# A change to a kernel

A Trainium2 kernel in raw Bass. Each change is traced through the code before it is run; then its result is given, and at the end why.

## The inputs

From the reference program:

~~~python
kernel_name = 'mk_decoder_postln_d1_seqx_r8_951b7f'
~~~

The reference program's inputs, by name, type and shape:

~~~text
x: float32 [32, 64, 256]
ctx_512: float32 [32, 64, 64]
L0_attn_Wq: float32 [256, 256]
L0_attn_Wk: float32 [256, 256]
L0_attn_Wv: float32 [256, 256]
L0_attn_Wg: float32 [256, 256]
L0_attn_Wp: float32 [256, 256]
L0_xattn_Wq: float32 [2048, 256]
L0_xattn_w_kc_q: float32 [16, 128, 192]
L0_xattn_w_kc_kv: float32 [16, 128, 64]
L0_xattn_W_qr: float32 [16, 192, 64]
L0_xattn_W_kr: float32 [16, 64, 64]
L0_xattn_Wo: float32 [256, 2048]
L0_ffn_gate_weight: float32 [32, 256]
L0_ffn_gate_up_proj: float32 [32, 192, 256]
L0_ffn_down_proj: float32 [32, 256, 96]
L0_ffn_layer_alpha: float32 []
~~~

## The kernel

This version passes the check below. Parts that the changes do not touch are left out, as marked.

~~~python
from contextlib import ExitStack
import numpy as np
import concourse.bass as bass
from concourse import mybir
F32 = mybir.dt.float32
F32R = mybir.dt.float32r
I32 = mybir.dt.int32
ALU = mybir.AluOpType
ACT = mybir.ActivationFunctionType
AX = mybir.AxisListType.X
P = 128
D = 256
KC = D // P
SEQ = 64
TOKENS = 32 * SEQ
TILES = 4
BT = TILES * P
BLOCKS = TOKENS // BT
SEQS = BT // SEQ
PAIRS = 8
DC = 64
DQ = 192
HALF = DQ // 2
EXPERTS = 32
# ... lines 25 to 27 left out
GROUP = 4
ROWS = GROUP * INTER // P
SHARE = INTER // ROWS
GROUPS = EXPERTS // GROUP
GW = GROUP * INTER
LN_EPS = 1e-5
RMS_EPS = float(np.finfo(np.float32).eps)
RSQRT_SEED = 1597463007.0
def build(nc, a, out, c_dram):
    ctx = ExitStack()
    sb = lambda stack, name, shape, dt=F32: stack.enter_context(nc.sbuf_tensor(name, shape, dt))
    sem = lambda name: ctx.enter_context(nc.semaphore(name))
    x2T_all = sb(ctx, "x2T_all", [P, KC, TOKENS])
    c_all = sb(ctx, "c_all", [P, BLOCKS * TILES, EXPERTS])
    ident = sb(ctx, "ident", [P, P])
    att = ExitStack()
    w_hi = sb(att, "w_hi", [P, 4, KC, D], F32R)
# ... lines 45 to 51 stand in the diff
    wp = sb(att, "wp", [P, KC, D])
    xb = sb(att, "xb", [P, TILES, D])
    xn = sb(att, "xn", [P, TILES, D])
    xT_hi = sb(att, "xT_hi", [P, KC, BT], F32R)
    xT_lo = sb(att, "xT_lo", [P, KC, BT], F32R)
    st = sb(att, "st", [P, BT])
# ... lines 58 to 69 stand in the diff
    rev_index = sb(att, "rev_index", [P, EXPERTS])
    alpha = sb(att, "alpha", [P, 1])
    small = sb(att, "small", [P, 160])
    stats = sb(att, "stats", [P, TILES, 6])
    rt = sb(att, "rt", [P, 4, TILES, EXPERTS])
    top = sb(att, "top", [P, TILES, TOPK])
    rs = sb(att, "rs", [P, 8, TILES])
# ... lines 77 to 83 left out
    qT, kT, gT = qkgv[:, 0:2], qkgv[:, 2:4], qkgv[:, 4:6]
    v = qkgv[:, 6:8].rearrange("p a (t d) -> p (a t) d", d=D)
    e = prod[:, 0:4, :].rearrange("p (k a) n -> p k (a n)", k=2)
    flat = roped[:, :, :, :].rearrange("p a b n -> p (a b n)")
# ... lines 88 to 100 stand in the diff
    f_hi = sb(ffn, "f_hi", [P, 2, KC * 2 * GW + ROWS * D], F32R)
    f_lo = sb(ffn, "f_lo", [P, 2, KC * 2 * GW + ROWS * D], F32R)
    cT = sb(ffn, "cT", [P, TOKENS])
    cb = sb(ffn, "cb", [P, 2, TOKENS])
    y_hi = sb(ffn, "y_hi", [P, KC, TOKENS], F32R)
    y_lo = sb(ffn, "y_lo", [P, KC, TOKENS], F32R)
    sg = sb(ffn, "sg", [P, 2, BT])
    su = sb(ffn, "su", [P, 2, BT])
    hc = sb(ffn, "hc", [P, 2, BT])
    h_hi = sb(ffn, "h_hi", [P, 3, BT], F32R)
    h_lo = sb(ffn, "h_lo", [P, 3, BT], F32R)
    res = sb(ffn, "res", [P, BLOCKS, TILES, D])
    fst = sb(ffn, "fst", [P, TILES, 6])
    fsm = sb(ffn, "fsm", [P, 24])
    fscale = sb(ffn, "fscale", [P, BLOCKS, 2, TILES])
# ... lines 116 to 122 left out
        return w[:, o:o + P]
    def down(w, j, m):
        o = GU + j * D + m * P
        return w[:, o:o + P]
# ... lines 127 to 132 stand in the diff
    s_raw0 = [sem(f"raw_w{c}_loaded") for c in "qkvg"]
    s_const, s_raw1, s_raw2, s_raw3 = map(sem, ("const_loaded", "raw_a_loaded", "raw_m_loaded", "raw_u_loaded"))
    s_whi, s_wlo = sem("w_hi_ready"), sem("w_lo_ready")
    s_zero = sem("zeros_ready")
    s_aps, s_ahi, s_alo = sem("a_in_psum"), sem("a_hi_ready"), sem("a_lo_ready")
    s_mps, s_m = sem("m_in_psum"), sem("m_ready")
# ... lines 139 to 155 left out
    s_q, s_rp, s_rope = sem("q_big_in_psum"), sem("rope_products_ready"), sem("roped_ready")
    s_qr, s_lq = sem("latent_q_in_psum"), sem("latent_q_ready")
# ... lines 158 to 161 left out
    s_x2t, s_x2T = sem("x2T_in_psum"), sem("x2T_ready")
    s_lg = sem("logits_in_psum")
    s_lsub, s_lexp, s_c = sem("logits_shifted"), sem("logits_exp_ready"), sem("routing_ready")
# ... lines 165 to 178 left out
    class Own:
        def __init__(self, eng, s):
            self.eng, self.s, self.n = eng, s, 0
        def step(self, ins):
            ins.then_inc(self.s, 1)
# ... lines 184 to 191 left out
    def split_matmuls(pe, dst, l_hi, l_lo, r_hi, r_lo, first, last, check=False):
        pe.matmul(dst, l_hi, r_hi, start=first, stop=False, skip_group_check=check)
        pe.matmul(dst, l_hi, r_lo, start=False, stop=False, skip_group_check=check)
        return pe.matmul(dst, l_lo, r_hi, start=False, stop=last, skip_group_check=check)
# ... lines 196 to 218 left out
    C_BANKS = (6, 7, 5, 4)
    def turn_c(pe, n):
# ... lines 221 to 224 left out
        for t in range(TILES):
            src = rt[:, 3, t, :] if n == LAST else c_all[:, TILES * n + t, :]
            mm = pe.transpose(ps[0:EXPERTS, C_BANKS[n], t * P:(t + 1) * P], src, ident[:])
        mm.then_inc(s_ctp, 1)
    def cT_out(act, n):
        act.wait_ge(s_q, 24 * BLOCKS)
        act.wait_ge(s_ctp, n + 1)
        act.activation(cT[0:EXPERTS, cols(n)], ps[0:EXPERTS, C_BANKS[n], :], ACT.Copy).then_inc(s_cT, 1)
    def y_hi_out(act, n):
        src = x2T[:] if n == LAST else x2T_all[:, :, cols(n)]
        if n == LAST:
            act.wait_ge(s_x2T, 4 * BLOCKS)
# ... lines 237 to 239 left out
        act.activation(y_hi[:, :, cols(n)], src, ACT.Copy).then_inc(s_yhi, 1)
    def y_lo_out(pool, n):
        src = x2T[:] if n == LAST else x2T_all[:, :, cols(n)]
        pool.wait_ge(s_yhi, n + 1)
        pool.tensor_tensor(y_lo[:, :, cols(n)], src, y_hi[:, :, cols(n)].bitcast(F32), ALU.subtract).then_inc(s_ylo, 1)
    def f_hi_out(act, w, part):
        s = slice(part * 768, (part + 1) * 768)
        act.activation(f_hi[:, w, s], f_raw[:, w, s], ACT.Copy).then_inc(s_fhi, 1)
# ... lines 248 to 252 left out
    def f_lo_part(dve, w, g, part):
        dve.wait_ge(s_fhi, g * 3 + part // 2 + 1)
        s = slice(part * 384, (part + 1) * 384)
        ins = dve.tensor_tensor(f_lo[:, w, s], f_raw[:, w, s], f_hi[:, w, s].bitcast(F32), ALU.subtract)
        if part == F_PARTS - 1:
            ins.then_inc(s_flo, 1)
# ... lines 259 to 273 left out
    def ffn_scalar(act, x2T_out):
        def body(it, first, last):
            base = it * STEPS
            def hi(k):
# ... lines 278 to 280 left out
                act.activation(h_hi[:, k % 3], hc[:, k % 2], ACT.Copy).then_inc(s_hhi, 1)
            for k in range(STEPS):
# ... lines 283 to 285 left out
                act.activation(sg[:, k % 2], bank(2 * (k % 2)), ACT.Silu).then_inc(s_sg, 1)
# ... lines 287 to 291 left out
                if first and k == LOGITS_STEP:
                    act.wait_ge(s_lsub, BLOCKS)
# ... lines 294 to 325 left out
    def ffn_sync(sp, keep_x2):
# ... lines 327 to 329 left out
        def load_c(w, g, n):
            rows = c_dram[g, :, cols(n)].unsqueeze(1).broadcast_to((GROUP, SHARE, BT))
            sp.dma_start(cb[:, w, cols(n)], rows).then_inc(s_cb[w][n], 16)
        def store_c(n):
            sp.wait_ge(s_cT, n + 1)
            sp.dma_start(c_dram.rearrange("g e t -> (g e) t")[:, cols(n)], cT[0:EXPERTS, cols(n)]).then_inc(s_cdram, 16)
# ... lines 336 to 338 left out
        sp.wait_ge(s_qr, PAIRS * BLOCKS)
# ... lines 340 to 355 left out
        for n in range(BLOCKS):
            sp.wait_ge(s_res, TILES * (n + 1) - 2 * (n == LAST))
# ... lines 358 to 361 left out
    def ffn_vector(dve, own, shift_logits, route):
        dve.sem_inc(s_acc, 1)
        def final_norm(n, part):
# ... lines 365 to 370 left out
            else:
# ... lines 372 to 377 left out
                dve.scalar_tensor_tensor(out=fscale[:, n, 1], in0=fmv[:, :, 0], scalar=-1.0, in1=fscale[:, n, 0],
                                         op0=ALU.mult, op1=ALU.mult).then_inc(s_scale, 1)
                dve.wait_ge(s_scale, n + 1)
        def body(it, first, last):
# ... lines 382 to 384 left out
            def accumulate(nb):
# ... lines 386 to 390 left out
                dve.tensor_tensor(acc[:, :, cols(n)], acc[:, :, cols(n)], ps[:, 6:8, :], ALU.add).then_inc(s_acc, 1)
            for k in range(STEPS):
# ... lines 393 to 397 left out
                dve.tensor_tensor(su[:, k % 2], sg[:, k % 2], bank(2 * (k % 2) + 1), ALU.mult).then_inc(s_su, 1)
# ... lines 399 to 403 left out
                dve.tensor_tensor(hc[:, k % 2], su[:, k % 2], cb[:, w, cols(n)], ALU.mult).then_inc(s_hc, 1)
# ... lines 405 to 418 left out
            if last:
# ... lines 420 to 426 left out
                for t in (2, 3):
                    dve.tensor_scalar(res[:, LAST, t], y[:, t], fmv[:, t, 0:1], fscale[:, LAST, 0, t:t + 1],
                                      ALU.subtract, ALU.mult).then_inc(s_res_end, 1)
        over_groups(dve, body)
    def ffn_tensor(pe, turn_x2, logits):
        def body(it, first, last):
            base = it * STEPS
            def up(k):
# ... lines 435 to 447 left out
                for gu, s in ((0, s_g), (1, s_up)):
                    for kc in range(KC):
                        mm = split_matmuls(pe, bank(f + gu), gate_up(f_hi[:, w], kc, gu, j), gate_up(f_lo[:, w], kc, gu, j),
                                           y_hi[:, kc, cols(n)], y_lo[:, kc, cols(n)], kc == 0, kc == KC - 1)
                    mm.then_inc(s, 1)
            def dn(k):
                w, n, j = place(k)
                pe.wait_ge(s_hlo, base + k + 1)
                if first and k == 0:
                    pe.wait_ge(s_r2, 4 * BLOCKS)
                    pe.wait_ge(s_x2T, 4 * BLOCKS)
                if j == 0:
                    pe.wait_ge(s_acc, it * NB + k // ROWS + 1)
                for m in range(KC):
                    mm = split_matmuls(pe, bank(6 + m), down(f_hi[:, w], j, m), down(f_lo[:, w], j, m),
                                       h_hi[:, k % 3], h_lo[:, k % 3], j == 0, j == ROWS - 1)
                mm.then_inc(s_d, 1)
            def turn_out(n):
                pe.wait_ge(s_acc, GROUPS * BLOCKS - BLOCKS + n + 2)
                if n == 1:
                    pe.wait_ge(s_res, TILES)
# ... lines 469 to 471 left out
                for t in range(TILES):
                    for m in range(KC):
                        c = n * BT + t * P
                        mm = pe.transpose(ps[:, f + t // 2, (t % 2) * D + m * P:(t % 2) * D + (m + 1) * P],
                                          acc[:, m, c:c + P], ident[:])
                mm.then_inc(s_ft, 1)
            for k in range(STEPS):
# ... lines 479 to 481 left out
                if first and k == X2_STEP:
                    pe.wait_ge(s_x2T, 4 * BLOCKS - 2)
                    turn_x2(LAST, 2, 7)
                    pe.wait_ge(s_ct, 8 * BLOCKS)
                    turn_x2(LAST, 3, 5)
                if first and k == LOGITS_STEP:
                    logits(LAST, LAST_LOGITS)
# ... lines 489 to 501 left out
    LAST = BLOCKS - 1
# ... lines 503 to 512 left out
    def _(sp):
        def load_x(b):
            sp.dma_start(xb[:], a["x"][b]).then_inc(s_xb, 16)
        def load_kv(b):
            for h in range(2):
                sp.dma_start(kv[64 * h:64 * h + 64, :, :], a["ctx_512"][b]).then_inc(s_kv, 16)
        load_x(0)
# ... lines 520 to 534 stand in the diff
        sp.dma_start(raw_kcq, a["L0_xattn_w_kc_q"]).then_inc(s_raw1, 16)
        sp.dma_start(raw_wq, a["L0_xattn_Wq"]).then_inc(s_raw1, 16)
        sp.wait_ge(s_wlo, 4)
        sp.dma_start(raw_kv, a["L0_xattn_w_kc_kv"]).then_inc(s_raw3, 16)
# ... lines 539 to 545 stand in the diff
            sp.dma_start(x2T_all[:, :, bass.ts(b, BT)], x2T[:]).then_inc(s_kept, 16)
        def keep_c(b):
            sp.wait_ge(s_c, b + 1)
            sp.dma_start(c_all[:, bass.ts(b, TILES), :], rt[:, 3, :, :]).then_inc(s_kept, 16)
# ... lines 550 to 560 left out
            keep_c(b)
        next_kv(LAST - 1)
        keep_x2(LAST - 1)
        keep_c(LAST - 1)
# ... lines 565 to 574 stand in the diff
            for lo, src in ((0, 32), (32, 0)):
                sink = ropek[:, 1, lo:lo + 32].unsqueeze(1).broadcast_to((P, SEQS, 32))
                pool.tensor_tensor(kt[:, :, lo:lo + 32], kv[:, :, src:src + 32], sink, ALU.mult).then_inc(s_kprod, 1)
            pool.wait_ge(s_kprod, 3 * b + 2)
            pool.tensor_tensor(kv[:], kv[:], cosk, ALU.mult).then_inc(s_kprod, 1)
        def diagonal(b):
            pool.wait_ge(s_kprod, 3 * b + 3)
            for h in range(2):
                r = slice(64 * h, 64 * h + 64)
# ... lines 584 to 587 left out
        def linear(b):
            rope_kv(b)
            diagonal(b)
        def pairs(b, later, following):
# ... lines 592 to 598 stand in the diff
                    pool.tensor_tensor(roped[:, p % 2, k], prod[:, 2 * k], prod[:, 2 * k + 1], ALU.add)\
                        .then_inc(s_rope, 1)
        def cross(b, following):
            if following:
# ... lines 603 to 613 left out
    def _(act):
        def squares(b):
            act.wait_ge(s_xb, 16 * b + 16)
            for t in range(TILES):
                act.activation(xn[:, t], xb[:, t], ACT.Square, accum_out=ss[:, t:t + 1]).then_inc(s_ss, 1)
        def xT_hi_out(b, m, s_in, s_done):
            act.wait_ge(s_in, 2 * b + m + 1)
            act.activation(xT_hi[:, m], bank((6, 7)[m]), ACT.Copy).then_inc(s_done, 1)
# ... lines 622 to 633 stand in the diff
                .then_inc(s_bdT, 1)
        def a_hi_out(k):
            p, kc = k // KC, k % KC
            act.wait_ge(s_aps, k + 1)
            act.activation(a_hi[:, kc, p, :], ps[:, k % 4, 0:384], ACT.Copy).then_inc(s_ahi, 1)
        def linear(b):
            squares(b)
            def w_hi_out(i):
                act.wait_ge(s_raw0[i], 16)
                act.activation(w_hi[:, i], raw_w[i], ACT.Copy).then_inc(s_whi, 1)
            w_hi_out(0)
            xT_hi_out(b, 0, s_xt, s_xthi)
            xT_hi_out(b, 1, s_xt, s_xthi)
            for i in range(1, 4):
# ... lines 648 to 656 stand in the diff
                a_hi_out(k)
            tanh(b, 6)
            tanh(b, 7)
            for k in range(4, 16):
                a_hi_out(k)
            for i in range(PAIRS // 2):
                act.wait_ge(s_ups, i + 1)
                act.activation(u_w[:, 2 * i:2 * i + 2, :], bank(4 + i % 2).rearrange("p (r d) -> p r d", d=D), ACT.Copy)\
                    .then_inc(s_u, 1)
            xT_hi_out(b, 0, s_x1t, s_x1hi)
            xT_hi_out(b, 1, s_x1t, s_x1hi)
            bdT_out(b, 0)
            bdT_out(b, 1)
        def pairs(b, later, following):
            act.wait_ge(s_x1, 4 * b + 4)
            if later:
                x2T_out(b - 1, 2, 6)
            else:
# ... lines 675 to 683 stand in the diff
                if following and p == 1:
                    act.wait_ge(s_x1c, b + 1)
                    squares(b + 1)
        def cross(b, following):
# ... lines 688 to 693 left out
            def turned(t):
                act.wait_ge(s_tp, 4 * b + t + 1)
                act.activation(at[:, t % 2], ps[:, 2:4, :].rearrange("p k (r s) -> p (k r) s", s=P), ACT.Copy)\
                    .then_inc(s_at, 1)
            def context(t):
                for h in range(2):
                    act.wait_ge(s_av, 8 * b + 2 * t + h + 1)
                    act.activation(ct[:, :, 64 * h:64 * h + 64], bank(4 + h).rearrange("p (r s) -> p r s", s=SEQ),
                                   ACT.Copy).then_inc(s_ct, 1)
            xout = lambda t: x2T_out(b, t, 5 if following else 7)
# ... lines 704 to 759 left out
    def _(dve):
# ... lines 761 to 778 left out
        def rms(b):
# ... lines 780 to 784 left out
            for t in range(TILES):
                dve.tensor_scalar(xn[:, t], xb[:, t], nt[:, 1, t:t + 1], None, ALU.mult).then_inc(s_xn, 1)
        def xT_lo_out(b, m, s_in, s_done):
            dve.wait_ge(s_in, 2 * b + m + 1)
            dve.tensor_tensor(xT_lo[:, m], bank(6 + m), xT_hi[:, m].bitcast(F32), ALU.subtract).then_inc(s_done, 1)
        def silu(b, i):
            dve.wait_ge(s_th, 8 * b + i + 1)
            dst = qkgv[:, (0, 1, 2, 3, 6, 7)[i]]
            dve.scalar_tensor_tensor(out=dst, in0=dst, scalar=1.0, in1=bank(6 + i % 2), op0=ALU.add, op1=ALU.mult)\
                .then_inc(s_pa, 1)
        def masked(b):
            dve.wait_ge(s_st, b + 1)
            dve.tensor_tensor(st[:].rearrange("p (t n) -> p t n", n=P), bank(6).rearrange("p (t n) -> p t n", n=P),
                              mask[:].unsqueeze(1).broadcast_to((P, TILES, P)), ALU.mult).then_inc(s_sm, 1)
        def gated(b, m):
            dve.wait_ge(s_ot, 2 * b + m + 1)
            dve.scalar_tensor_tensor(out=gT[:, m], in0=gT[:, m], scalar=1.0, in1=bank((7, 6)[m]),
                                     op0=ALU.add, op1=ALU.mult).then_inc(s_og, 1)
        def residual1(b, i):
            dve.wait_ge(s_y, 2 * b + i + 1)
            dve.scalar_tensor_tensor(
                out=xn[:, 2 * i:2 * i + 2], in0=bank(7 - i).rearrange("p (t n) -> p t n", n=D), scalar=1.0 / 16,
                in1=xb[:, 2 * i:2 * i + 2], op0=ALU.mult, op1=ALU.add).then_inc(s_r1, 1)
        def norm1(b):
            dve.wait_ge(s_r1, 2 * b + 2)
            own.need()
            norm_rows(xn, 0, TILES, s_x1)
        def a_lo_out(k):
            p, kc = k // KC, k % KC
            dve.wait_ge(s_ahi, k + 1)
            dve.tensor_tensor(a_lo[:, kc, p, :], ps[:, k % 4, 0:384], a_hi[:, kc, p, :].bitcast(F32), ALU.subtract)\
                .then_inc(s_alo, 1)
        def linear(b):
            rms(b)
            def w_lo_out(i):
                dve.wait_ge(s_whi, i + 1)
                dve.tensor_tensor(w_lo[:, i], raw_w[i], w_hi[:, i].bitcast(F32), ALU.subtract).then_inc(s_wlo, 1)
# ... lines 822 to 841 left out
            xT_lo_out(b, 0, s_x1hi, s_x1lo)
            xT_lo_out(b, 1, s_x1hi, s_x1lo)
            dve.wait_ge(s_tables, 4 * 16)
# ... lines 845 to 854 stand in the diff
                if following and p == 6:
# ... lines 856 to 872 stand in the diff
                    shift_logits(b - 1, LOGITS)
                if later and 2 <= p < 5:
                    route(b - 1, 2 * p - 4)
                    route(b - 1, 2 * p - 3)
            own.restart()
# ... lines 878 to 884 stand in the diff
                dve.wait_ge(s_sc, 8 * b + 2 * t + i + 1)
                sc = heads(bank(i))
                m = mx[:, t % 2, 8 * i:8 * i + 8]
# ... lines 888 to 890 left out
                dve.tensor_tensor(heads(e[:, t % 2, i * 512:(i + 1) * 512]), sc, bc(m, SEQ), ALU.subtract)\
                    .then_inc(s_sub, 1)
        def normalise(b, t, halves=(0, 1)):
            for i in halves:
# ... lines 895 to 901 left out
                dve.tensor_tensor(w, w, bc(sm[:, 1, 8 * i:8 * i + 8], SEQ), ALU.mult).then_inc(s_nrm, 1)
        def residual2(b, t, f):
# ... lines 904 to 906 left out
            dve.tensor_tensor(x1[:, t], ps[:, f, 0:D], x1[:, t], ALU.add).then_inc(s_r2, 1)
        def norm2(b, t):
            dve.wait_ge(s_r2, 4 * b + t + 1)
            own.need()
            norm_rows(x1, t, 1, s_x2)
        r0, r1, r2, r3 = (rt[:, k] for k in range(4))
        row = lambda k: rs[:, k, :]
        rb = lambda k: bc(row(k), EXPERTS)
# ... lines 915 to 920 left out
        def shift_logits(b, place):
# ... lines 922 to 925 left out
            dve.tensor_tensor(r0, lg, rb(0), ALU.subtract).then_inc(s_lsub, 1)
        def route(b, part):
# ... lines 928 to 970 left out
            else:
# ... lines 972 to 978 left out
                dve.tensor_tensor(r3, r2, rb(2), ALU.mult).then_inc(s_c, 1)
# ... lines 980 to 1034 left out
    def _(pe):
        def turn_x(b, m, s_in, s_done):
            for t in range(TILES):
                pe.wait_ge(s_in, 4 * b + t + 1)
                mm = pe.transpose(ps[:, 6 + m, t * P:(t + 1) * P], xn[:, t, m * P:(m + 1) * P], ident[:])
            mm.then_inc(s_done, 1)
        def projection(b, i):
# ... lines 1042 to 1046 left out
            if w == 2:
                for t in (2 * m, 2 * m + 1):
                    s = slice(t * P, (t + 1) * P)
                    for kc in range(KC):
                        mm = split_matmuls(pe, ps[:, 6 + m, (t % 2) * D:(t % 2 + 1) * D], xT_hi[:, kc, s],
                                           xT_lo[:, kc, s], w_hi[:, w, kc, :], w_lo[:, w, kc, :],
                                           kc == 0, kc == KC - 1)
            else:
                s = slice(m * P, (m + 1) * P)
                for kc in range(KC):
                    mm = split_matmuls(pe, bank(6 + m), w_hi[:, w, kc, s], w_lo[:, w, kc, s], xT_hi[:, kc, :],
                                       xT_lo[:, kc, :], kc == 0, kc == KC - 1)
            mm.then_inc(s_pj, 1)
        def self_scores(b):
            pe.wait_ge(s_th, 8 * b + 7)
            for t in range(TILES):
                s = slice(t * P, (t + 1) * P)
                for kc in range(KC):
                    mm = pe.matmul(ps[:, 6, s], kT[:, kc, s], qT[:, kc, s], start=kc == 0, stop=kc == KC - 1)
            mm.then_inc(s_st, 1)
        def self_context(b, m):
# ... lines 1068 to 1071 left out
            for t in range(TILES):
                s = slice(t * P, (t + 1) * P)
                mm = pe.matmul(ps[:, 7 - m, s], v[:, t, m * P:(m + 1) * P], st[:, s], start=True, stop=True)
            mm.then_inc(s_ot, 1)
        def attn_out(b, i):
            pe.wait_ge(s_og, 2 * b + 2)
            for t in (2 * i, 2 * i + 1):
                for kc in range(KC):
                    mm = pe.matmul(ps[:, 7 - i, (t % 2) * D:(t % 2 + 1) * D], gT[:, kc, t * P:(t + 1) * P],
                                   wp[:, kc, :], start=kc == 0, stop=kc == KC - 1)
            mm.then_inc(s_y, 1)
        def turn_kv(b, i, f):
            pe.wait_ge(s_bd, 2 * b + 2)
            for q in range(4 * i, 4 * i + 4):
# ... lines 1086 to 1098 stand in the diff
            for k in range(k0, k1):
                p, kc = k // KC, k % KC
                if k >= 4:
# ... lines 1102 to 1114 stand in the diff
            for i in range(PAIRS // 2):
                if i >= 2:
                    pe.wait_ge(s_u, i - 1)
                for p in (2 * i, 2 * i + 1):
                    for h in range(2):
# ... lines 1120 to 1129 stand in the diff
            for t in range(TILES):
                for kc in range(KC):
                    mm = pe.matmul(place[:, t * EXPERTS:(t + 1) * EXPERTS], x2T[:, kc, t * P:(t + 1) * P],
                                   gate_w[:, kc, :], start=kc == 0, stop=kc == KC - 1)
            mm.then_inc(s_lg, 1)
        def linear(b):
# ... lines 1136 to 1160 left out
            pe.wait_ge(s_u, PAIRS // 2)
            pe.wait_ge(s_alo, PAIRS * KC)
            turn_kv(b, 0, KV_BANKS[0])
            turn_kv(b, 1, KV_BANKS[1])
            pe.wait_ge(s_tables, 4 * 16)
            pe.sem_inc(s_kept, 1)
        def pairs(b, later, following):
            def latent_q(p):
                if p == 0:
                    pe.wait_ge(s_bdT, 2 * b + 2)
                if p == 0 and later:
                    pe.wait_ge(s_x2T, 4 * b - 1)
                if p == 1 and later:
# ... lines 1174 to 1183 stand in the diff
                if p == 1:
                    pe.wait_ge(s_bdT, 2 * b + 2)
                if later and p == 1:
                    turn_x2(b - 1, 2, 6)
                    pe.wait_ge(s_r2, 4 * b)
                    pe.wait_ge(s_ct, 8 * b)
                if p >= 2:
                    pe.wait_ge(s_rp, 24 * b + 3 * p - 3)
                for k in range(3):
                    s = slice(k * P, (k + 1) * P)
                    for kc in range(KC):
                        mm = split_matmuls(pe, bank(3 * (p % 2) + k), a_hi[:, kc, p, s], a_lo[:, kc, p, s],
                                           xT_hi[:, kc, :], xT_lo[:, kc, :], kc == 0, kc == KC - 1)
                    mm.then_inc(s_q, 1)
                if later and p == 2:
                    logits(b - 1, LOGITS)
# ... lines 1200 to 1206 stand in the diff
            def scores(t):
                pe.wait_ge(s_rp, 24 * b + 24)
                for p in range(PAIRS):
                    if t >= 1 and p % 4 == 0:
                        pe.wait_ge(s_sub, 8 * b + 2 * t - 1 + p // 4)
                    if t == 0:
                        pe.wait_ge(s_lq, 8 * b + p + 1)
                    for h in range(2):
                        mm = pe.matmul(ps[64 * h:64 * h + 64, p // 4, (p % 4) * P:(p % 4 + 1) * P],
                                       lq[:, p, t * P + 64 * h:t * P + 64 * h + 64], bdT[:, 2 * t + h, :],
                                       start=True, stop=True)
                    if p % 4 == 3:
                        mm.then_inc(s_sc, 1)
            def turn(t):
                for p in range(PAIRS):
                    if p % 4 == 0:
                        pe.wait_ge(s_nrm, 8 * b + 2 * t + p // 4 + 1)
                    mm = pe.transpose(ps[:, 2 + p // 4, (p % 4) * P:(p % 4 + 1) * P], e[:, t % 2, p * P:(p + 1) * P],
                                      ident[:])
                mm.then_inc(s_tp, 1)
            def context(t):
# ... lines 1228 to 1232 left out
                for h in range(2):
                    if following and t == 3 and h == 1:
                        pe.wait_ge(s_x2T, 4 * b + 2)
                    if not following and t >= 1:
                        pe.wait_ge(s_ct, 8 * b + 2 * t)
                    pe.matmul(bank(4 + h), bd[:, 2 * t + h, :], at[:, t % 2, :, 64 * h:64 * h + 64],
                              start=True, stop=True).then_inc(s_av, 1)
            def project(t):
# ... lines 1241 to 1244 left out
                for p in range(PAIRS):
                    mm = pe.matmul(ps[:, f, 0:D], ct[:, p, :], u_w[:, p, :], start=p == 0, stop=p == PAIRS - 1)
                mm.then_inc(s_uo, 1)
            def xout(t):
                if following:
                    pe.wait_ge(s_ct, 8 * b + 6)
                if t >= 1:
                    pe.wait_ge(s_x2T, 4 * b + t)
                turn_x2(b, t, 5 if following else 7)
            if following:
                pe.wait_ge(s_lq, 8 * b + 7)
                turn_x(n, 0, s_xn, s_xt)
                pe.wait_ge(s_lq, 8 * b + 8)
# ... lines 1258 to 1296 left out
            else:
                pe.wait_ge(s_lq, 8 * b + 7)
                turn_c(pe, 0)
                pe.wait_ge(s_lq, 8 * b + 8)
                turn_c(pe, 1)
                pe.wait_ge(s_rp, 24 * b + 24)
# ... lines 1303 to 1322 left out
        ffn_tensor(pe, turn_x2, logits)
    ctx.close()
def _constants():
    f = np.float32
    c = {"ident": np.eye(P, dtype=f)}
    j, i = np.arange(P)[:, None], np.arange(P)[None, :]
    c["mask"] = ((j // SEQ == i // SEQ) & (j <= i)).astype(f)
    def table(dim):
        inv = (f(1.0) / np.power(f(10000.0), np.arange(0, dim, 2, dtype=f) / f(dim))).astype(f)
# ... lines 1332 to 1343 stand in the diff
    c["rev_index"] = np.tile(np.arange(EXPERTS, 0, -1, dtype=f)[None], (P, 1))
    return c
def kernel(**inputs):
    import concourse.bacc as bacc
# ... lines 1348 to 1363 stand in the diff
                            .transpose(0, 1, 3, 2, 4).reshape(GROUPS, P, ROWS * D),
        "L0_ffn_layer_alpha": x["L0_ffn_layer_alpha"].reshape(1, 1),
        **_constants(),
    }
    nc = bacc.Bacc("TRN2", target_bir_lowering=False, num_devices=1)
    arrays = {n: np.ascontiguousarray(v) for n, v in lay.items()}
    aps = {n: nc.dram_tensor("in_" + n, v.shape, mybir.dt.from_np(v.dtype), kind="ExternalInput").ap()
           for n, v in arrays.items()}
    out = nc.dram_tensor("out", (BLOCKS, P, TILES, D), F32, kind="ExternalOutput").ap()
    c_dram = nc.dram_tensor("routing", (GROUPS, GROUP, TOKENS), F32).ap()
    build(nc, aps, out, c_dram)
    got = run(nc, [{"in_" + n: v for n, v in arrays.items()}], core_ids=[0]).results[0]["out"]
    return np.ascontiguousarray(got.transpose(0, 2, 1, 3)).reshape(32, SEQ, D)
~~~

## The check

Each version is built for the chip and then run in the instruction-level simulator with its race detector on. The run must end, and the outputs must be finite and agree with the reference within bounds. A version can fail by a data race, a semaphore race, a deadlock, NaN or inf, wrong values, a read of memory that it has not written, or a refusal by the build. The simulator fills memory that was never written with NaN and refuses most reads of bytes that still belong to an earlier tile.

## Change 1, to the kernel above

~~~diff
--- before.py
+++ after.py
@@ -45,7 +45,7 @@
     w_lo = sb(att, "w_lo", [P, 4, KC, D], F32R)
     a_hi = sb(att, "a_hi", [P, KC, PAIRS, 3 * P], F32R)
     a_lo = sb(att, "a_lo", [P, KC, PAIRS, 3 * P], F32R)
-    m_w = sb(att, "m_w", [P, PAIRS, 3 * P])
+    m_w = sb(att, "m_w", [P, PAIRS, 4 * DC])
     ropeq = sb(att, "ropeq", [P, 6, SEQ])
     ropek = sb(att, "ropek", [P, 2, DC])
     mask = sb(att, "mask", [P, P])
@@ -58,12 +58,12 @@
     qkgv = sb(att, "qkgv", [P, PAIRS, BT])
     lq = sb(att, "lq", [P, PAIRS, BT])
     u_w = sb(att, "u_w", [P, PAIRS, D])
-    roped = sb(att, "roped", [P, 2, 3, BT])
+    roped = sb(att, "roped", [P, 2, 4, BT])
     kv = sb(att, "kv", [P, SEQS, DC])
     kt = sb(att, "kt", [P, SEQS, DC])
     bd = sb(att, "bd", [P, SEQS, P])
     bdT = sb(att, "bdT", [P, SEQS, P])
-    prod = sb(att, "prod", [P, 6, BT])
+    prod = sb(att, "prod", [P, 4, BT])
     x1 = sb(att, "x1", [P, TILES, D])
     x2T = sb(att, "x2T", [P, KC, BT])
     gate_w = sb(att, "gate_w", [P, KC, EXPERTS])
@@ -88,13 +88,14 @@
     at = flat[:, 0:2048].rearrange("p (k r s) -> p k r s", k=2, s=P)
     ct = flat[:, 2048:3072].rearrange("p (r s) -> p r s", s=P)
     raw_wq = lq[:, :, :].rearrange("p r n -> p (r n)").rearrange("p (h c) -> p h c", h=16)
-    raw_kcq = flat.rearrange("p (h q) -> p h q", h=16)
+    raw_kcq = flat[:, 0:3072].rearrange("p (h q) -> p h q", h=16)
     x2f = x2T_all[:, :, :].rearrange("p c n -> p (c n)")
-    l_qr = x2f[:, 0:3072].rearrange("p (r t n) -> p r t n", r=PAIRS, t=3)
-    r_kr = x2f[:, 3072:4096].rearrange("p (r n) -> p r n", r=PAIRS)
+    l_qr = x2f[:, 0:2048].rearrange("p (r k n) -> p r k n", r=PAIRS, k=4)
+    r_kr = x2f[:, 2048:2560].rearrange("p (r n) -> p r n", r=PAIRS)
     raw_wo = x2f.rearrange("p (h n) -> p h n", h=16)
     raw_kv = prod[:, 0:2, :].rearrange("p a n -> p (a n)").rearrange("p (h d) -> p h d", h=16)
-    raw_w = [prod[:, i, :].rearrange("p (c n) -> p c n", n=D) for i in range(2, 6)]
+    raw_w = [w.rearrange("p (c n) -> p c n", n=D)
+             for w in (prod[:, 2, :], prod[:, 3, :], roped[:, 1, 2, :], roped[:, 1, 3, :])]
     att.close()
     ffn = ExitStack()
     f_raw = sb(ffn, "f_raw", [P, 2, KC * 2 * GW + ROWS * D])
@@ -127,6 +128,9 @@
     ps = ctx.enter_context(nc.psum_tensor("ps", [P, 8, 512], F32))
     bank = lambda i: ps[:, i, :]
     KV_BANKS = (3, 5)
+    m_bank = lambda g, h: 4 + (g + h) % 2
+    q_bank = lambda p, h: (6 if p < PAIRS - 1 else 2, 7)[h]
+    q_cols = lambda p: slice(p % 2 * 256, p % 2 * 256 + 256)
     LOGITS = ps[:, 7, KC * P:KC * P + TILES * EXPERTS]
     LAST_LOGITS = ps[:, 4, 0:TILES * EXPERTS]
     s_ident, s_tables = sem("ident_loaded"), sem("tables_loaded")
@@ -520,15 +524,8 @@
         sp.dma_start(ident[:], a["ident"]).then_inc(s_ident, 16)
         for i, name in enumerate(("L0_attn_Wq", "L0_attn_Wk", "L0_attn_Wv", "L0_attn_Wg")):
             sp.dma_start(raw_w[i], a[name]).then_inc(s_raw0[i], 16)
-        qr, kr = a["L0_xattn_W_qr"], a["L0_xattn_W_kr"]
-        sp.wait_ge(s_zero, 1)
-        for dst, src in (
-            (l_qr[0:64, :, 0, 0:96], qr[:, :, 0, 0:96]), (l_qr[0:64, :, 1, 0:96], qr[:, :, 0, 96:192]),
-            (l_qr[64:128, :, 0, 96:128], qr[:, :, 1, 0:32]), (l_qr[64:128, :, 1, 96:128], qr[:, :, 1, 96:128]),
-            (l_qr[64:128, :, 2, 0:64], qr[:, :, 1, 32:96]), (l_qr[64:128, :, 2, 64:128], qr[:, :, 1, 128:192]),
-            (r_kr[0:64, :, 0:64], kr[:, :, 0, :]), (r_kr[64:128, :, 64:128], kr[:, :, 1, :]),
-        ):
-            sp.dma_start(dst, src).then_inc(s_raw2, 16)
+        sp.dma_start(x2f[:, 0:2048], a["L0_xattn_W_qr"]).then_inc(s_raw2, 16)
+        sp.dma_start(x2f[:, 2048:2560], a["L0_xattn_W_kr"]).then_inc(s_raw2, 16)
         for dst, name in ((mask[:], "mask"), (ropek[:], "ropek"), (wp[:], "L0_attn_Wp")):
             sp.dma_start(dst, a[name]).then_inc(s_const, 16)
         load_kv(0)
@@ -539,7 +536,7 @@
         for dst, name in ((ropeq[:], "ropeq"), (rev_index[:], "rev_index"), (gate_w[:], "L0_ffn_gate_weight")):
             sp.dma_start(dst, a[name]).then_inc(s_tables, 16)
         sp.dma_start(alpha[:], a["L0_ffn_layer_alpha"].broadcast_to((P, 1))).then_inc(s_tables, 16)
-        sp.wait_ge(s_mps, PAIRS)
+        sp.wait_ge(s_mps, PAIRS // 2)
         sp.dma_start(raw_wo, a["L0_xattn_Wo"]).then_inc(s_raw3, 16)
         def keep_x2(b):
             sp.wait_ge(s_x2T, 4 * b + 4)
@@ -565,10 +562,9 @@
         ffn_sync(sp, keep_x2)
     @block.gpsimd
     def _(pool):
-        pool.memset(x2f, 0.0).then_inc(s_zero, 1)
         pool.memset(bd[:, :, :], 0.0).then_inc(s_zero, 1)
         pool.wait_ge(s_const, 3 * 16)
-        pool.wait_ge(s_zero, 2)
+        pool.wait_ge(s_zero, 1)
         cosk = ropek[:, 0, :].unsqueeze(1).broadcast_to((P, SEQS, DC))
         def rope_kv(b):
             pool.wait_ge(s_kv, 32 * b + 32)
@@ -592,7 +588,7 @@
             if later:
                 pool.wait_ge(s_uo, 4 * b)
             for p in range(PAIRS):
-                for k in range(3):
+                for k in range(2):
                     pool.wait_ge(s_rp, 24 * b + 3 * p + k + 1)
                     if p >= 2 and k == 0:
                         pool.wait_ge(s_qr, 8 * b + p - 1)
@@ -622,12 +618,12 @@
         def tanh(b, i):
             act.wait_ge(s_pj, 8 * b + i + 1)
             act.activation(qkgv[:, (0, 1, 2, 3, 6, 7, 4, 5)[i]], bank(6 + i % 2), ACT.Tanh, scale=0.5).then_inc(s_th, 1)
-        def x2T_out(b, t, f):
+        def x2T_out(b, t, f, o=0):
             act.wait_ge(s_x2t, 4 * b + t + 1)
             if t == 0:
                 act.wait_ge(s_kept, 32 * b + 1)
             act.activation(x2T[:, :, t * P:(t + 1) * P],
-                           ps[:, f, 0:KC * P].rearrange("p (c s) -> p c s", c=KC), ACT.Copy).then_inc(s_x2T, 1)
+                           ps[:, f, o:o + KC * P].rearrange("p (c s) -> p c s", c=KC), ACT.Copy).then_inc(s_x2T, 1)
         def bdT_out(b, i):
             act.wait_ge(s_bdt, 2 * b + i + 1)
             act.activation(bdT[:, 4 * i:4 * i + 4, :].rearrange("p s n -> p (s n)"), bank(KV_BANKS[i]), ACT.Copy)\
@@ -648,9 +644,12 @@
                 w_hi_out(i)
             tanh(b, 0)
             tanh(b, 1)
-            for p in range(PAIRS):
-                act.wait_ge(s_mps, p + 1)
-                act.activation(m_w[:, p, :], ps[:, 4 + p % 2, 0:384], ACT.Copy).then_inc(s_m, 1)
+            for g in range(PAIRS // 2):
+                act.wait_ge(s_mps, g + 1)
+                for h in range(2):
+                    act.activation(m_w[64 * h:64 * h + 64, 2 * g:2 * g + 2, :],
+                                   ps[64 * h:64 * h + 64, m_bank(g, h), :].rearrange("p (r n) -> p r n", r=2),
+                                   ACT.Copy).then_inc(s_m, 1)
             for i in range(2, 6):
                 tanh(b, i)
             for k in range(4):
@@ -675,9 +674,14 @@
                 act.activation(x1[:], xn[:], ACT.Copy).then_inc(s_x1c, 1)
             for p in range(PAIRS):
                 act.wait_ge(s_qr, 8 * b + p + 1)
-                act.activation(lq[:, p], bank(6 + p % 2), ACT.Copy).then_inc(s_lq, 1)
+                for h in range(2):
+                    for th in range(2):
+                        r = 64 * (h ^ th)
+                        ins = act.activation(lq[64 * h:64 * h + 64, p, 256 * th:256 * th + 256],
+                                             ps[r:r + 64, q_bank(p, h), q_cols(p)], ACT.Copy)
+                ins.then_inc(s_lq, 1)
                 if later and p == 0:
-                    x2T_out(b - 1, 3, 7)
+                    x2T_out(b - 1, 3, 6, 256)
                     act.activation(x1[:], xn[:], ACT.Copy).then_inc(s_x1c, 1)
                     act.wait_ge(s_lsub, b)
                     act.activation(rt[:, 1], rt[:, 0], ACT.Exp).then_inc(s_lexp, 1)
@@ -845,10 +849,9 @@
             own.step(dve.tensor_scalar(neg, alpha[:], 0.0, None, ALU.is_lt))
             own.restart()
         t64 = lambda ap: ap.rearrange("p (s n) -> p s n", n=SEQ)
-        def times(dst, src, table, r=slice(0, P), o=slice(0, P)):
+        def times(dst, src, table):
             return dve.tensor_tensor(
-                t64(prod[o, dst, :]), t64(ps[r, src, :]),
-                ropeq[r, table, :].unsqueeze(1).broadcast_to((r.stop - r.start, SEQS, SEQ)), ALU.mult)
+                t64(dst), t64(bank(src)), ropeq[:, table, :].unsqueeze(1).broadcast_to((P, SEQS, SEQ)), ALU.mult)
         def pairs(b, later, following):
             own.need()
             for p in range(PAIRS):
@@ -856,17 +859,18 @@
                     rms(b + 1)
                 f = 3 * (p % 2)
                 for k in range(3):
-                    if p >= 1:
-                        dve.wait_ge(s_rope, 24 * b + 3 * p - 2 + k)
                     if k < 2:
+                        if p >= 1:
+                            dve.wait_ge(s_rope, 16 * b + 2 * p - 1 + k)
                         dve.wait_ge(s_q, 24 * b + 3 * p + 2)
-                        times(2 * k, f + k, 2 * k)
-                        times(2 * k + 1, f + 1 - k, 2 * k + 1).then_inc(s_rp, 1)
+                        times(prod[:, 2 * k], f + k, 2 * k)
+                        times(prod[:, 2 * k + 1], f + 1 - k, 2 * k + 1).then_inc(s_rp, 1)
                     else:
+                        if p >= 2:
+                            dve.wait_ge(s_qr, 8 * b + p - 1)
                         dve.wait_ge(s_q, 24 * b + 3 * p + 3)
-                        times(4, f + 2, 4)
-                        times(5, f + 2, 5, slice(64, 128), slice(0, 64))
-                        times(5, f + 2, 5, slice(0, 64), slice(64, 128)).then_inc(s_rp, 1)
+                        times(roped[:, p % 2, 2], f + 2, 4)
+                        times(roped[:, p % 2, 3], f + 2, 5).then_inc(s_rp, 1)
                 if later and p == 0:
                     norm2(b - 1, 3)
                 if later and p == 1:
@@ -878,7 +882,7 @@
         heads = lambda ap: ap.rearrange("p (h l) -> p h l", l=SEQ)
         def shift(b, t):
             if t == 0:
-                dve.wait_ge(s_rope, 24 * b + 24)
+                dve.wait_ge(s_rope, 16 * b + 16)
             if t >= 2:
                 dve.wait_ge(s_tp, 4 * b + t - 1)
             for i in range(2):
@@ -1086,13 +1090,17 @@
                 mm = pe.transpose(ps[:, f, (q % 4) * P:(q % 4 + 1) * P], bd[:, q, :], ident[:])
             mm.then_inc(s_bdt, 1)
         def fold_m():
-            pe.wait_ge(s_raw2, 8 * 16)
-            for p in range(PAIRS):
-                if p >= 2:
-                    pe.wait_ge(s_m, p - 1)
-                for t in range(3):
-                    mm = pe.matmul(ps[:, 4 + p % 2, t * P:(t + 1) * P], l_qr[:, p, t, :], r_kr[:, p, :],
-                                   start=True, stop=True)
+            pe.wait_ge(s_raw2, 2 * 16)
+            for g in range(PAIRS // 2):
+                if g >= 2:
+                    pe.wait_ge(s_m, 2 * g - 2)
+                for p in (2 * g, 2 * g + 1):
+                    for k in range(4):
+                        for h in range(2):
+                            r = slice(64 * h, 64 * h + 64)
+                            o = (p % 2 * 4 + k) * DC
+                            mm = pe.matmul(ps[r, m_bank(g, h), o:o + DC], l_qr[r, p, k, :], r_kr[r, p, :],
+                                           start=True, stop=True)
                 mm.then_inc(s_mps, 1)
         def fold_a(k0, k1):
             pe.wait_ge(s_raw1, 32)
@@ -1102,13 +1110,11 @@
                     pe.wait_ge(s_alo, k - 3)
                 o = ps[:, k % 4, 0:384]
                 l = [raw_wq[:, 2 * p + h, kc * P:(kc + 1) * P] for h in range(2)]
-                w0 = raw_kcq[:, 2 * p, :].rearrange("p (g q) -> p g q", g=2)
-                w1 = raw_kcq[:, 2 * p + 1, :].rearrange("p (g q) -> p g q", g=2)
-                ab = o[:, 0:256].rearrange("p (g q) -> p g q", g=2)
-                pe.matmul(ab[:, :, 0:96], l[0], w0, start=True, stop=True)
-                pe.matmul(ab[:, :, 96:128], l[1], w1[:, :, 0:32], start=True, stop=True)
-                pe.matmul(o[:, 256:384].rearrange("p (g q) -> p g q", g=2), l[1], w1[:, :, 32:96],
-                          start=True, stop=True).then_inc(s_aps, 1)
+                for h in range(2):
+                    mm = pe.matmul(o.rearrange("p (k n) -> p k n", k=3)[:, :, 64 * h:64 * h + 64], l[h],
+                                   raw_kcq[:, 2 * p + h, :].rearrange("p (k n) -> p k n", k=3),
+                                   start=True, stop=True)
+                mm.then_inc(s_aps, 1)
         def fold_u():
             pe.wait_ge(s_raw3, 32)
             pe.wait_ge(s_m, PAIRS)
@@ -1120,10 +1126,10 @@
                         mm = pe.matmul(ps[64 * h:64 * h + 64, 4 + i % 2, (p % 2) * D:(p % 2 + 1) * D],
                                        raw_kv[:, 2 * p + h, :], raw_wo[:, 2 * p + h, :], start=True, stop=True)
                 mm.then_inc(s_ups, 1)
-        def turn_x2(b, t, f):
+        def turn_x2(b, t, f, o=0):
             pe.wait_ge(s_x2, 4 * b + t + 1)
             for m in range(KC):
-                mm = pe.transpose(ps[:, f, m * P:(m + 1) * P], x1[:, t, m * P:(m + 1) * P], ident[:])
+                mm = pe.transpose(ps[:, f, o + m * P:o + (m + 1) * P], x1[:, t, m * P:(m + 1) * P], ident[:])
             mm.then_inc(s_x2t, 1)
         def logits(b, place):
             pe.wait_ge(s_x2T, 4 * b + 4)
@@ -1174,10 +1180,18 @@
                     pe.wait_ge(s_lsub, b)
                 if p >= 2:
                     pe.wait_ge(s_lq, 8 * b + p - 1)
-                for k in range(3):
-                    pe.wait_ge(s_rope, 24 * b + 3 * p + k + 1)
-                    mm = pe.matmul(bank(6 + p % 2), m_w[:, p, k * P:(k + 1) * P], roped[:, p % 2, k, :],
-                                   start=k == 0, stop=k == 2)
+                for k in range(4):
+                    if k < 2:
+                        pe.wait_ge(s_rope, 16 * b + 2 * p + k + 1)
+                    elif k == 2:
+                        pe.wait_ge(s_rp, 24 * b + 3 * p + 3)
+                    pe.nop(nofuse=True)
+                    for h in range(2):
+                        for th in range(2):
+                            i = slice(64 * h, 64 * h + 64)
+                            r = 64 * (h ^ th)
+                            mm = pe.matmul(ps[r:r + 64, q_bank(p, h), q_cols(p)], m_w[i, p, k * DC:(k + 1) * DC],
+                                           roped[i, p % 2, k, 256 * th:256 * th + 256], start=k == 0, stop=k == 3)
                 mm.then_inc(s_qr, 1)
             pe.wait_ge(s_x1lo, 2 * b + 2)
             for p in range(PAIRS):
@@ -1200,7 +1214,7 @@
                 if p >= 1:
                     latent_q(p - 1)
                 if later and p == 1:
-                    turn_x2(b - 1, 3, 7)
+                    turn_x2(b - 1, 3, 6, 256)
             latent_q(PAIRS - 1)
         def cross(b, following):
             n = b + 1
@@ -1332,12 +1346,11 @@
         ang = np.repeat(np.arange(SEQ, dtype=f)[:, None] * inv[None, :], 2, axis=1)
         return np.sin(ang).astype(f), np.cos(ang).astype(f)
     sin, cos = table(DQ)
-    up = np.r_[0:96, 0:32]
-    cu = np.r_[32:96]
-    c["ropeq"] = np.ascontiguousarray(np.stack([
-        cos[:, up].T, -sin[:, up].T, cos[:, up + HALF].T, sin[:, up + HALF].T,
-        np.concatenate([cos[:, cu], cos[:, cu + HALF]], 1).T,
-        np.concatenate([sin[:, cu + HALF], -sin[:, cu]], 1).T], axis=1)).astype(f)
+    low, high = np.arange(0, 64), np.arange(64, 96)
+    rows = np.stack([cos[:, low], -sin[:, low], cos[:, low + HALF], sin[:, low + HALF],
+                     np.concatenate([cos[:, high], cos[:, high + HALF]], 1),
+                     np.concatenate([sin[:, high + HALF], -sin[:, high]], 1)])
+    c["ropeq"] = np.ascontiguousarray(np.tile(rows.transpose(2, 0, 1), (2, 1, 1))).astype(f)
     sin, cos = table(DC)
     sin = np.concatenate([-sin[:, :32], sin[:, 32:]], 1)
     c["ropek"] = np.ascontiguousarray(np.tile(np.stack([cos, sin], axis=1), (2, 1, 1))).astype(f)
@@ -1348,16 +1361,18 @@
     from concourse.bass_utils import run_bass_kernel_spmd as run
     x = {k: np.asarray(v) for k, v in inputs.items()}
     tiles = lambda w: w.reshape(-1, P, w.shape[-1]).transpose(1, 0, 2)
+    order = np.r_[0:64, 96:160, 64:96, 160:192, 160:192, 64:96]
     lay = {
         "x": x["x"].reshape(BLOCKS, TILES, P, D).transpose(0, 2, 1, 3),
         "ctx_512": x["ctx_512"].reshape(BLOCKS, SEQS, SEQ, DC).transpose(0, 2, 1, 3),
         **{n: tiles(x[n].T) for n in ("L0_attn_Wq", "L0_attn_Wk", "L0_attn_Wv", "L0_attn_Wg", "L0_attn_Wp",
                                       "L0_ffn_gate_weight", "L0_xattn_Wo")},
         "L0_xattn_Wq": tiles(x["L0_xattn_Wq"]),
-        "L0_xattn_w_kc_q": x["L0_xattn_w_kc_q"].transpose(1, 0, 2),
+        "L0_xattn_w_kc_q": x["L0_xattn_w_kc_q"][:, :, order[0:DQ]].transpose(1, 0, 2),
         "L0_xattn_w_kc_kv": x["L0_xattn_w_kc_kv"].transpose(1, 0, 2),
-        "L0_xattn_W_qr": x["L0_xattn_W_qr"].reshape(PAIRS, 2, DQ, 64).transpose(3, 0, 1, 2),
-        "L0_xattn_W_kr": x["L0_xattn_W_kr"].reshape(PAIRS, 2, DC, 64).transpose(3, 0, 1, 2),
+        "L0_xattn_W_qr": x["L0_xattn_W_qr"][:, order].reshape(PAIRS, 2, 4 * 64, 64).transpose(1, 3, 0, 2)
+                         .reshape(P, PAIRS * 4 * 64),
+        "L0_xattn_W_kr": x["L0_xattn_W_kr"].reshape(PAIRS, 2, DC, 64).transpose(1, 3, 0, 2).reshape(P, PAIRS * DC),
         "L0_ffn_gate_up_proj": x["L0_ffn_gate_up_proj"].reshape(GROUPS, GROUP, 2, ROWS, SHARE, KC, P)
                                .transpose(0, 6, 5, 2, 3, 1, 4).reshape(GROUPS, P, KC * 2 * GW),
         "L0_ffn_down_proj": x["L0_ffn_down_proj"].transpose(0, 2, 1).reshape(GROUPS, GROUP, ROWS, SHARE, D)
~~~

### Trace

1. The hunks, in diff order.
 - SBUF shapes: `m_w` 384 to 256 columns per pair, `roped` 3 to 4 slots, `prod` 6 to 4.
 - Views: `raw_kcq` on `flat[:, 0:3072]`; `l_qr`, `r_kr` packed in `x2f`; two `raw_w` moved into `roped[:, 1, 2:4]`.
 - New `m_bank`, `q_bank`, `q_cols`: PSUM banks 4/5 for `m`, and 6/7 (2/7 for the last pair) for latent q, in column halves.
 - SP: two whole loads on `s_raw2`; `s_mps` target 4.
 - Pool: the `x2f` memset goes, `s_zero` target 1, two `s_rope` per pair.
 - ACT: `x2T_out` gets an offset, `m_w` copies by half, `lq` copies in four pieces, x2T row 3 from bank 6 columns 256:512.
 - DVE: `times` gets a destination; k=2 writes `roped` slots 2 and 3; `s_rope` counts change.
 - PE: `fold_m`, `fold_a`, `turn_x2` offset, `latent_q` with four k and nops, `turn_x2(b - 1, 3, 6, 256)`.
 - Host: `ropeq`, `order`, the weight layouts.

2. Space. Per partition `m_w` loses 4096 bytes, `roped` gains 4096 and `prod` loses 4096. The total shrinks.

3. Views of `roped`. `flat` is now 4096 words. `raw_w[2]` and `raw_w[3]` lie at (1*4+2)*512 = 3072 and 3584; `raw_kcq` ends at 3072. They are disjoint. `e` and `raw_kv` still fit in `prod`'s four slots.

4. Does anything still read `x2f` words that the memset used to zero? `l_qr` covers 0:2048 and `r_kr` 2048:2560, both written in full on 128 partitions by the two loads; `fold_m` waits `s_raw2` at 32. `raw_wo` then overwrites all 4096 after `s_mps` 4, the last group's increment. `s_zero` is incremented once by the `bd` memset and Pool waits for 1. No gap is visible.

5. `fold_m`. g=0: h=0 writes rows 0–63 of bank 4, h=1 rows 64–127 of bank 5. g=1: rows 0–63 of bank 5 and rows 64–127 of bank 4. ACT's reads of g=0 are in other bank × quadrant cells than PE's writes of g=1. g=2 waits `s_m` 2, g=3 waits 4: both reads of group g-2. Eight increments in all meet `fold_u`'s `s_m` 8. Different row tiles (h) never share a bank at one time. This one holds.

6. `fold_a`. For each h the output has three runs of 64 columns, at 0, 128, 256 plus 64h, with start and stop together, so bits cleared in the bank cost nothing. All 384 columns are written before `s_aps`.

7. Rotary algebra. `order` gives k=2 dims 64:96,160:192 and k=3 dims 160:192,64:96. `roped` slot 3 multiplies rows of dims 64:96 by sin[160:192], feeding the weights of 160:192, and rows 160:192 by -sin[64:96], feeding 64:96. That is the rotation, summed by the matmul instead of Pool. `np.tile` repeats it for both heads. Signs agree.

8. Counts. Pool gives 2 `s_rope` per pair, 16 a block. DVE p=1, k=0 waits 16b+1 (pair 0's k=0 sum); k=1 waits 16b+2. `latent_q` p=0 waits 16b+1, 16b+2, then `s_rp` 24b+3. p=7 waits 16b+15, 16b+16, `s_rp` 24b+24. `shift` waits 16b+16. All reachable.

9. New DVE writes to `roped[:, p % 2, 2:4]`. Slot 0 is flat 1024:2048, which is `at[:, 1]`, read by block b-1's context(3). DVE waits `s_q` of block b first, incremented by a later PE matmul; the Trainium skill (tensor engine) says MATMULs complete in program order. From p=2, `s_qr` 8b+p-1 means that `latent_q(p-2)` has finished. Closed.

10. `latent_q` accumulation. For one pair, h=0 takes bank 6 (rows 0–63 for th=0, 64–127 for th=1), h=1 takes bank 7 with rows swapped. Each start clears only its own quadrants, and pairs are complete before the next pair starts on PE, so sums survive. ACT reads back rows 64*(h^th) of `q_bank(p, h)` into rows 64h of `lq`, which matches.

11. Do PE and ACT share a bank between consecutive pairs? Before, pair p used bank 6+p%2, so `s_lq >= 8b+p-1` (pair p-2 drained) was enough. Now pair p and pair p-1 both use banks 6 and 7 on all four quadrants, and differ only in columns 0:256 and 256:512. The wait is still `if p >= 2: pe.wait_ge(s_lq, 8 * b + p - 1)`, covering pairs up to p-2 only. Block 0, p=1: no `s_lq` wait at all. Its other waits are `s_rope` 3 and 4 and `s_rp` 6, produced by Pool and DVE, neither of which waits for ACT's `lq` copy in the lines printed. So PE's write of bank 6 columns 256:512 is unordered with ACT's read of bank 6 columns 0:256.

12. p=2 waits `s_lq` 1: ACT's copy of pair 1 may still be reading both banks. At the end, `latent_q(6)` is followed directly by `latent_q(7)`: the h=0 part moves to bank 2, but h=1 stays in bank 7 at columns 256:512 while ACT reads pair 6 from bank 7 at 0:256. PE waits `s_lq` 6 there, not 7. There are no q matmuls between them to give ACT time; ACT starts on `s_qr` 7, just when PE may go on. Overlap in time is likely.

13. `turn_x2(b - 1, 3, 6, 256)` comes right after `latent_q(0)` in later blocks and writes bank 6 columns 256:512; its wait is only `s_x2`, from DVE's norm2. ACT may then be reading pair 0 from bank 6 columns 0:256. This is a second such pair. By contrast `logits` at p=2 waits `s_x2T` 4b, which follows ACT's copy of pair 0, and `latent_q(1)` in later blocks waits `s_lsub`, so bank 7 is clean there.

14. Does disjointness of columns save it? The Trainium skill (PSUM) says no: two engines in the same bank × quadrant at once collide even at different columns, and the chip neither stalls nor arbitrates. Nothing here separates them by quadrant, as `m_bank` does in step 5.

15. Weighing. Space, aliases, counts, algebra and initial writes hold. The unchanged `s_lq` wait leaves PE writing banks 6 and 7 while ACT drains the previous pair, starting with block 0's pair 1 and most exposed at pair 7. Values in bytes do not overlap, so wrong numbers are less likely to be the first report than a bank conflict. The forecast is a data race of the PSUM bank kind.

Verdict before the run: it fails with a data race (chance of passing: 14 in 100).

### Result

The version failed with a data race.

~~~text
PsumBankConflict: PSUM bank conflict (core 0): PE WRITE(ps) and the earlier Activation READ(ps) both use PSUM bank 6, partitions 0-31, and nothing orders them: the earlier instruction is Activation instruction #52 and engine PE is only synchronized with Activation instructions through #50.
Prior Instruction I-636 : ACT Activation wait:S[latent_q_in_psum]>=1 out=[dt.float32@lq_set:[[4096, 64], [1, 256]]] in=[dt.float32@ps_set+3072:[[4096, 64], [1, 256]], 0, 1, 0] func=ActivationFunctionType.Copy 
Current Instruction I-4511 :  PE Matmult out=[dt.float32@ps_set+3328:[[4096, 64], [1, 256]]] in=[dt.float32@roped_set+2048:[[4096, 64], [1, 256]], dt.float32@m_w_set+256:[[2048, 64], [1, 64]]] start_tensor_calc=True stop_tensor_calc=False tile_size=(64, 64) tile_position=(0, 0) 
~~~

## Trying a fix

Step 11 found it: `ps_set+3072` is pair 0 in bank 6, read by ACT; `ps_set+3328` is pair 1's first write there. `latent_q` must wait for `s_lq` of the preceding pair, as `q_bank` shares banks. Step 13's `turn_x2(b - 1, 3, 6, 256)` needs `s_lq` too.

~~~diff
--- before.py
+++ after.py
@@ -1179,6 +1179,6 @@
                 if p == 1 and later:
                     pe.wait_ge(s_lsub, b)
-                if p >= 2:
-                    pe.wait_ge(s_lq, 8 * b + p - 1)
+                if p >= 1:
+                    pe.wait_ge(s_lq, 8 * b + p)
                 for k in range(4):
                     if k < 2:
@@ -1215,4 +1215,5 @@
                     latent_q(p - 1)
                 if later and p == 1:
+                    pe.wait_ge(s_lq, 8 * b + 1)
                     turn_x2(b - 1, 3, 6, 256)
             latent_q(PAIRS - 1)
~~~

`s_lq` at 8b+p follows all four copies of pair p-1, so both q banks are idle before pair p, and bank 7 before pair 7. The transpose likewise follows pair 0's copies. ACT gives each count after `s_qr` of an earlier `latent_q`, before its own waits on `s_x2t` or `s_lsub`, so no cycle shows. `squares(b + 1)` stands before pair 2's copy and rests on left-out SP waits, a small deadlock risk. A second fault hidden in later blocks weighs more. Chance of passing: 86 in 100.

The patched version passed the check.

The pass confirms that waiting for pair p-1 ends the conflict; nothing ran the wait before `turn_x2` alone, and the patched version was not run on a chip. It cures the fault, giving up the overlap of `latent_q(p)` with ACT's copy of pair p-1, also for pair 7's bank 2 part; the q matmuls that PE issues between `latent_q(p-1)` and `latent_q(p)` may still overlap that copy, but not pair 2's in later blocks, which follow the wait before `turn_x2`. The forecast's "before its own waits on `s_x2t` or `s_lsub`" is false in later blocks: 8b+1 follows the `s_x2t` wait of `x2T_out(b - 1, 2, 6)`, whose transpose PE issues before `latent_q(0)`, and comes only before row 3's `s_x2t` wait and the `s_lsub` wait; 8b+2 follows all three. Its `squares` risk guessed at left-out lines.

## Why change 1 failed

The deciding rule, in the message and the Trainium skill's PSUM page: two engines are kept apart by bank × quadrant; disjoint columns do not help. Before the change, `turn_x2(b - 1, 3, 7)` stayed clear of pair 0 in bank 6. A chip would be harmed where the accesses overlap in time: the page measures `PSUM_COLLISION` and wrong reads for TensorE writes against ScalarE reads.

The trace in hindsight. Step 11 decided it.

Step 5 is false in "Different row tiles (h) never share a bank at one time": g=0 ends with h=1 in bank 5 and g=1 starts with h=0 in bank 5, with no wait for g < 2. They write rows 64–127 and rows 0–63, so different quadrants, and the message does not concern them.

Step 12's `s_lq` 6 at pair 7 recounts correctly. Its "just when PE may go on" leaves out that PE first waits for `s_rope` 15 before pair 7's first matmul, so the overlap in time that it calls likely is not shown by the code.

Step 13's second fault, `turn_x2(b - 1, 3, 6, 256)` against ACT's read of pair 0, is sound by the code but no message names it. The patched version orders it with `s_lq` 8b+1.

To carry over. When a change replaces alternating PSUM banks by column halves of the same banks, recount each wait that let the writer run ahead of the reader: the reader's previous trip must now be finished, because columns do not separate two engines in one bank and quadrant.
